# A change to a kernel

A Trainium2 kernel in raw Bass. Each change is traced through the code before it is run; then its result is given, and at the end why.

## The inputs

From the reference program:

~~~python
kernel_name = 'mk_cond_resid_d2_seqx_r8_51c48e'
~~~

The reference program's inputs, by name, type and shape:

~~~text
x: float32 [128, 32, 512]
itok_B_78_3631: int32 [128]
itok_B_6_15: int32 [128]
L0_cond_log_dt: float32 [32]
L0_cond_C: float32 [32, 64, 2]
L0_cond_log_A_real: float32 [32, 64]
L0_cond_A_imag: float32 [32, 64]
L0_cond_D: float32 [32]
L1_cond_base_weight: float32 [512, 512]
L1_cond_base_bias: float32 [512]
L1_cond_lora_A_w: float32 [32, 16, 512]
L1_cond_lora_B_w: float32 [32, 512, 16]
~~~

## The kernel

This version passes the check below. Parts that the changes do not touch are left out, as marked.

~~~python
import math
from contextlib import ExitStack
import concourse.bass as bass
from concourse import mybir
F32 = mybir.dt.float32
F32R = mybir.dt.float32r
I32 = mybir.dt.int32
ALU = mybir.AluOpType
ACT = mybir.ActivationFunctionType
P = 128
NB, NH, L = 128, 32, 512
NS = 64
LC = L // P
AD, R = 32, 16
NA, NC = 16, 32
NL = NA + NC
BT = P // NH
NT = NB // BT
BR = BT * R
PAD = P + L
assert NA * NC == L and 2 * NS == P and 2 * BR == P
INV_2PI = 1 / (2 * math.pi)
TWO_PI_HI = 6.28125
TWO_PI_LO = 2 * math.pi - TWO_PI_HI
TURN = 6.283185
SMALL_TURN = 6.283184
ROUND = 1.5 * 2.0 ** 23
# ... lines 28 to 30 left out
def expm1_terms(n):
    pts = [math.log(2) / 2 * math.cos((2 * i + 1) * math.pi / (2 * n)) for i in range(n)]
    div = [math.expm1(p) / p for p in pts]
    for j in range(1, n):
        for i in range(n - 1, j - 1, -1):
            div[i] = (div[i] - div[i - 1]) / (pts[i] - pts[i - j])
    poly = [div[-1]]
    for i in range(n - 2, -1, -1):
        poly = [(poly[k - 1] if k else 0.0) - (pts[i] * poly[k] if k < len(poly) else 0.0)
                for k in range(len(poly) + 1)]
        poly[0] += div[i]
    return poly
EXPM1 = expm1_terms(6)
GROUPS = ((0, 8), (8, 16), (16, 24), (24, 32))
G = 8
NG = len(GROUPS)
XS = 4
SS = 6
ZS = 4
KS = 2
XP = 2
XT = 4
TS = 2
YS = 4
BS = 4
OS = XS
AHEAD = 6
EARLY = NH - 2
EARLY_T = 2
NW = 4
PRE = 8
X_AT = {7: 8, 10: 9, 13: 10, 15: 11, 18: 12, 20: 13, 22: 14, 24: 15}
IDS_AT = 5
A_AT, B_AT, W_AT = {9: 0, 12: 1}, {17: 0, 19: 1}, {24: 0, 26: 1}
XT_AT = 30
SPLIT_A = {17: 0, 18: 1, 19: 2, 20: 3}
SPLIT_B = {23: 0, 24: 1, 25: 2, 26: 3}
SPLIT_W = {29: 0, 30: 1, 31: 2}
K_AFTER = {2: 7, 3: 14}
WARM_0, WARM_1 = 15, 2
MAGS_AT = {4: (24, 28), 5: (28, 32)}
STEPS_AT = {2: (4, 5, 6, 7, 8, 9), 3: (10, 11, 12, 13, 14, 15)}
QA = 2
BC = AD * R // NW
assert BC == P and G * (NA + NL) == L and NW == LC == XT and EARLY % XS == TS
def build(nc, x_conv, x_tile, params, table, d_row, length, ids_all, w_t, bias, a_t, b_rows, out):
    ctx = ExitStack()
    with ctx:
        def sb(name, shape, dt=F32):
            return ctx.enter_context(nc.sbuf_tensor(name, shape, dt))
        def pb(name, shape):
            return ctx.enter_context(nc.psum_tensor(name, shape, F32))
        def sem(name):
            return ctx.enter_context(nc.semaphore(name))
        k_pad = nc.dram_tensor("k_pad", (NH, PAD, 2), F32, kind="Internal").ap()
        b_tab = nc.dram_tensor("b_tab", (2 * AD * R, L), F32, kind="Internal").ap()
        par = sb("par", [P, 7, NH])
        tab = sb("tab", [P, NL + 3])
        dt = sb("dt", [P, NH])
        ea = sb("ea", [P, NH])
        zr = sb("zr", [P, NH])
        zi = sb("zi", [P, NH])
        th = sb("th", [P, NH])
        th_1 = sb("th_1", [P, NH])
        ez = sb("ez", [P, NH])
        rc = sb("rc", [P, 2, NH])
        rr = sb("rr", [P, 2, NH])
        ex = sb("ex", [P, 4, NH])
        ex_i = sb("ex_i", [P, NH], I32)
        an = sb("an", [P, 2, NH])
# ... lines 101 to 105 left out
        sm = sb("sm", [P, 8, NH])
        mag = sb("mag", [P, NH, NL])
        with nc.sbuf_tensor("work", [P, BS, G * (NA + NL)], F32) as work:
            pass
        b_hl = sb("b_hl", [P, BS, L], F32R)
        uu, vv, xx, sines = (work[:, n, :].rearrange("p (h l) -> p h l", h=G) for n in range(BS))
        g2 = work[:, 1, 0:G * 2 * NA].rearrange("p (h o a) -> p h o a", h=G, o=2)
# ... lines 113 to 131 left out
        ids = sb("ids", [P, NB + NT], I32)
        id_f = sb("id_f", [P, 2, NB + NT])
        b_idx = sb("b_idx", [P, NT], I32)
        ag = sb("ag", [P, TS, LC, 2, BT, R], F32R)
        own = sb("own", [BR, NH, BT])
        bias_sb = sb("bias_sb", [P, L])
# ... lines 138 to 141 left out
        h_m = sb("h_m", [BR, TS, P])
        h_hi = sb("h_hi", [P, TS, P], F32R)
        h_lo = sb("h_lo", [P, TS, P], F32R)
        o_sb = a_raw[:, :, :].rearrange("p a k -> p (a k)").rearrange("p (s l) -> p s l", s=OS)
# ... lines 146 to 149 left out
        h_ps = z_ps
        def y_bank(s):
            return (y_ps, k_ps)[s % YS // TS][:, s % TS, :]
        par_in, table_in, d_in, len_in, ids_in = (sem(n) for n in ("par_in", "table_in", "d_in", "len_in", "ids_in"))
        bias_in = sem("bias_in")
# ... lines 155 to 161 left out
        stored = [sem(f"stored{s}") for s in range(OS)]
        tab_hi_stored, tab_lo_stored = sem("tab_hi_stored"), sem("tab_lo_stored")
        k_stored, pad_stored, strip_begun = sem("k_stored"), sem("pad_stored"), sem("strip_begun")
        pool_step, dve_step = sem("pool_step"), sem("dve_step")
        pos_ready, zeroed, eye_ready, own_ready = (sem(n) for n in ("pos_ready", "zeroed", "eye_ready", "own_ready"))
        ea_ready, zr_ready, th_ready, rc_ready, rec_ready, ez_ready = (
            sem(n) for n in ("ea_ready", "zr_ready", "th_ready", "rc_ready", "rec_ready", "ez_ready"))
        scaled, mags, turn_ready, angle_ready, cs_ready, phased = (
            sem(n) for n in ("scaled", "mags", "turn_ready", "angle_ready", "cs_ready", "phased"))
        k_hi_put = sem("k_hi_put")
        reduced, sines_ready, factors, k_done, k_hi_done, k_lo_done = (
            sem(n) for n in ("reduced", "sines_ready", "factors", "k_done", "k_hi_done", "k_lo_done"))
        conv_done, z_masked = sem("conv_done"), sem("z_masked")
        x1_done, x1_early, xhi_early, xlo_early = (sem(n) for n in ("x1_done", "x1_early", "xhi_early", "xlo_early"))
        xc_hi_done, xc_lo_done = sem("xc_hi_done"), sem("xc_lo_done")
        w_eye, w_hi_done, w_split = sem("w_eye"), sem("w_hi_done"), sem("w_split")
        a_hi_done, a_split, ids_ready = sem("a_hi_done"), sem("a_split"), sem("ids_ready")
        gathered, act_gathered, idx_ready = (sem(n) for n in ("gathered", "act_gathered", "idx_ready"))
        xhi_done, xlo_done, tab_hi, tab_lo = sem("xhi_done"), sem("xlo_done"), sem("tab_hi"), sem("tab_lo")
        h_done, hb_done, hs_done, h2_done, hm_done, hhi_done, hlo_done = (
            sem(n) for n in ("h_done", "hb_done", "hs_done", "h2_done", "hm_done", "hhi_done", "hlo_done"))
        base_done, y_done, o_done = sem("base_done"), sem("y_done"), sem("o_done")
        def in_chunks(a):
            return a.rearrange("p (c n) -> p c n", c=LC)
        def z_rows(t, h0=0, h1=NH):
            return z_all[:, h0:h1, :, bass.ds(t * BT, BT)].rearrange("p h c b -> p c h b")
        def by_head(a, h0=0, h1=NH):
            return a.rearrange("p c (h b) -> p c h b", b=BT)[:, :, h0:h1, :]
        block = ctx.enter_context(nc.Block())
        @block.sync
        def _(sp):
            def load_pair(n):
                sp.dma_start(z_all[:, n * XP:(n + 1) * XP, :, :].rearrange("p h c b -> p h (c b)"),
                             x_conv[:, n * XP:(n + 1) * XP, :]).then_inc(x_landed[n], 16)
            def load_half(to, src, n, done):
                c = to.shape[1] // 2
                sp.dma_start(to[:, n * c:(n + 1) * c, :], src[:, n * c:(n + 1) * c, :]).then_inc(done[n], 16)
            def store_table(e, part, done):
                rows = b_tab[e * AD * R:(e + 1) * AD * R, :].rearrange("(p n) l -> p n l", n=NW)
                sp.dma_start(rows, part).then_inc(done, 16)
            sp.dma_start(par[:, :, :], params).then_inc(par_in, 16)
            sp.dma_start(tab[:, :], table).then_inc(table_in, 16)
            load_pair(0)
            load_pair(1)
# ... lines 206 to 208 left out
            def load_strip(h, s, j0, j1, done):
                src = bass.AP(tensor=k_pad.tensor, offset=k_pad.offset + 2 * (h * PAD + 1 + j0),
                              ap=[[2, P], [1, 2 * (j1 - j0)]])
                sp.dma_start(strip[:, s, j0:j1, :].rearrange("p l e -> p (l e)").bitcast(F32), src).then_inc(done, 16)
            def load_x_tile(t, s):
                sp.dma_start(x_t[:, s, :], x_tile[t]).then_inc(xt_landed[s], 16)
            sp.wait_ge(pad_stored, 16)
            for h in range(NH):
# ... lines 217 to 228 left out
                if h == IDS_AT:
                    sp.dma_start(ids[:, :], ids_all).then_inc(ids_in, 16)
                if h in A_AT:
                    load_half(a_raw, a_t, A_AT[h], a_in)
# ... lines 233 to 239 left out
            def store(t, s):
                sp.wait_ge(o_done, t + 1)
                rows_of = out.rearrange("(t b h) l -> t h b l", b=BT, h=NH)[bass.ds(t, 1), :, :, :]
                sp.dma_start(rows_of.rearrange("o h b l -> (o h) b l"), o_sb[:, s, :]).then_inc(stored[s], 16)
            def pass_tile(t, s):
                sp.wait_ge(xlo_done, t + (1 - XT))
                load_x_tile(t, s % XT)
                if not isinstance(t, int) or t >= AHEAD:
                    store(t - AHEAD, (s - AHEAD) % OS)
            load_x_tile(1, 1)
            store_table(0, b_hl[:, :, :].bitcast(F32), tab_hi_stored)
            store_table(1, b_lo, tab_lo_stored)
            sp.dma_start(bias_sb[:, :], bias.to_broadcast((P, L))).then_inc(bias_in, 16)
            load_x_tile(2, 2)
            load_x_tile(3, 3)
# ... lines 255 to 261 left out
            for n in range(2):
                cols = slice(n * L // 2, (n + 1) * L // 2)
                sp.wait_ge(o_done, NT + n)
                rows_of = out.rearrange("(t b h) l -> t h b l", b=BT, h=NH)[NT - 1:NT, :, :, cols]
                sp.dma_start(rows_of.rearrange("o h b l -> (o h) b l"), o_sb[:, OS - 1, cols]).then_inc(stored[OS - 1], 16)
            for s in range(OS):
                sp.wait_ge(stored[s], 16 * (NT // OS + s // (OS - 1)))
        @block.gpsimd
        def _(pool):
            steps = [0]
            def link(ins):
                steps[0] += 1
                ins.then_inc(pool_step, 1)
                pool.wait_ge(pool_step, steps[0])
            g = nc.gpsimd
            g.memset(zero[:, :], 0.0).then_inc(zeroed, 1)
# ... lines 278 to 280 left out
            g.affine_select(out=eye[:, :], in_=eye[:, :], compare_op=ALU.not_equal, fill=1.0,
                            base=0, pattern=[[-1, P]], channel_multiplier=1).then_inc(eye_ready, 1)
            pool.wait_ge(eye_ready, 1)
            ai = par[:, 1, :]
            turn = cs_x[:, 1, :]
            def twice(a):
                return a.unsqueeze(1).to_broadcast((P, 2, NH))
            pool.wait_ge(par_in, 16)
            pool.wait_ge(table_in, 16)
            link(g.tensor_scalar(par[:, 3:5, :], par[:, 3:5, :], tab[:, NL:NL + 1], None, ALU.mult))
            link(g.tensor_tensor(sm[:, 1, :], ai, ai, ALU.mult))
            link(g.tensor_tensor(sm[:, 6:8, :], par[:, 4:6, :], twice(ai), ALU.mult))
            pool.wait_ge(ea_ready, 1)
            link(g.tensor_tensor(sm[:, 0, :], ea[:, :], ea[:, :], ALU.mult))
            link(g.tensor_tensor(sm[:, 2, :], sm[:, 0, :], sm[:, 1, :], ALU.add))
# ... lines 296 to 298 left out
            link(g.tensor_tensor(mm[:, 0, 1, :], sm[:, 5, :], sm[:, 7, :], ALU.add))
            pool.wait_ge(th_ready, 1)
            g.tensor_scalar(rc[:, 1, :], th[:, :], -1.0, 1.0, ALU.mult, ALU.add).then_inc(rc_ready, 1)
            pool.wait_ge(rc_ready, 1)
            link(g.tensor_scalar(th_1[:, :], th[:, :], 1.0, 1.0, ALU.mult, ALU.add))
            pool.wait_ge(turn_ready, 1)
            link(g.tensor_scalar(an[:, 0, :], turn, -0.25, None, ALU.is_lt))
            link(g.tensor_scalar(an[:, 0, :], an[:, 0, :], -0.25, None, ALU.add))
            g.tensor_tensor(cs_x[:, 0, :], an[:, 0, :], turn, ALU.add).then_inc(angle_ready, 1)
            pool.wait_ge(rec_ready, 1)
            g.tensor_tensor(ez[:, :], th_1[:, :], rr[:, 1, :], ALU.mult).then_inc(ez_ready, 1)
            link(g.tensor_tensor(mm[:, 1, 1, :], sm[:, 6, :], sm[:, 4, :], ALU.subtract))
            link(g.tensor_tensor(mm[:, 1, 0, :], sm[:, 5, :], sm[:, 7, :], ALU.add))
            four = mm[:, :, :, :].rearrange("p o t h -> p (o t) h")
            g.tensor_tensor(four, four, rr[:, 0, :].unsqueeze(1).to_broadcast((P, 4, NH)), ALU.mult).then_inc(scaled, 1)
            pool.wait_ge(scaled, 1)
            pool.wait_ge(factors, 2)
            g.iota(pos, pattern=[[P, LC], [0, NB]], base=0, channel_multiplier=1).then_inc(pos_ready, 1)
            link(g.memset(own[:, :, :], 1.0))
            link(g.affine_select(out=own[:, :, :], in_=own[:, :, :], compare_op=ALU.is_ge, fill=0.0, base=0,
                                 pattern=[[0, NH], [-R, BT]], channel_multiplier=1))
            g.affine_select(out=own[:, :, :], in_=own[:, :, :], compare_op=ALU.is_ge, fill=0.0, base=R - 1,
                            pattern=[[0, NH], [R, BT]], channel_multiplier=-1).then_inc(own_ready, 1)
            pool.wait_ge(own_ready, 1)
            link(g.memset(h_lo[BR:P, :, :].bitcast(F32), 0.0))
            def split_w(n):
                pool.wait_ge(w_hi_done, n + 1)
                g.tensor_tensor(w_lo[:, n, :], w_sb[:, n, :], w_hi[:, n, :].bitcast(F32),
                                ALU.subtract).then_inc(w_split, 1)
            for n in range(NW):
                part = slice(n * AD // NW, (n + 1) * AD // NW)
                pool.wait_ge(a_hi_done, n + 1)
                g.tensor_tensor(a_hl[:, part, 1, :], a_raw[:, part, :], a_hl[:, part, 0, :].bitcast(F32),
                                ALU.subtract).then_inc(a_split, 1)
            pool.wait_ge(a_split, NW)
            for n in range(NW):
                pool.wait_ge(tab_hi, n + 1)
                g.tensor_tensor(b_lo[:, n, :], b_raw[:, n, :], b_hl[:, n, :].bitcast(F32),
                                ALU.subtract).then_inc(tab_lo, 1)
            def gather(t, s):
                for q in range(QA, BT):
                    i = pool.value_load(ids[0:1, t * BT + q:t * BT + q + 1], min_val=0, max_val=AD - 1)
                    src = a_hl[:, bass.ds(i, 1), :, :].bitcast(F32).rearrange("p o e (c r) -> p (o e) c r", c=LC)
                    last = g.tensor_copy(ag[:, s, :, :, q, :].rearrange("p c e r -> p e c r"), src)
                last.then_inc(gathered, 1)
            def gather_b(t):
                g.indirect_dma_start(out=b_hl[:, t % BS, :].bitcast(F32), out_offset=None, in_=b_tab,
                                     in_offset=bass.IndirectOffsetOnAxis(ap=b_idx[:, t:t + 1], axis=0)
                                     ).then_inc(b_landed[t % BS], 16)
            pool.wait_ge(ids_ready, 1)
            for t in range(TS):
                gather(t, t)
            def add_ones(c):
                pool.wait_ge(w_in[c // 2], 16)
                d = w_sb[:, c, c * P:(c + 1) * P]
                g.tensor_tensor(d, d, eye[:, :], ALU.add).then_inc(w_eye, 1)
            add_ones(0)
            add_ones(1)
            split_w(0)
            add_ones(2)
            add_ones(3)
            split_w(1)
            split_w(2)
            split_w(3)
            pool.wait_ge(idx_ready, 1)
            pool.wait_ge(tab_hi_stored, 16)
            pool.wait_ge(tab_lo_stored, 16)
            for t in range(NT):
                if t >= TS:
                    pool.wait_ge(h_done, t + (1 - TS))
                    gather(t, t % TS)
                if t >= BS:
                    pool.wait_ge(y_done, t + (1 - BS))
                gather_b(t)
        @block.scalar
        def _(act):
            def split_w(n):
                act.wait_ge(w_eye, n + 1)
                act.activation(w_hi[:, n, :], w_sb[:, n, :], ACT.Copy).then_inc(w_hi_done, 1)
            def split_x(h):
                act.wait_ge(x_landed[h // XP], 16)
                if h >= XS:
                    act.wait_ge(conv_done, h + 1 - XS)
                act.activation(xp[:, h % XS, :, 0, :], z_all[:, h, :, :], ACT.Copy).then_inc(xc_hi_done, 1)
            def group_sines(k):
                n = GROUPS[k][1] - GROUPS[k][0]
                act.wait_ge(reduced, k + 1)
                act.activation(sines[:, 0:n, :], xx[:, 0:n, :], ACT.Sin, scale=TURN).then_inc(sines_ready, 1)
# ... lines 387 to 414 left out
            def magnitudes(h0, h1):
                for h in range(h0, h1):
                    act.activation(mag[:, h, :], tab[:, 0:NL], ACT.Exp, scale=zr[:, h:h + 1]).then_inc(mags, 1)
            magnitudes(*GROUPS[0])
            act.wait_ge(angle_ready, 1)
# ... lines 420 to 431 left out
            for h in range(XS, NH):
# ... lines 433 to 441 left out
                if h in SPLIT_B:
                    n = SPLIT_B[h]
                    act.wait_ge(b_in[n // 2], 16)
                    act.wait_ge(factors, 2 * NG)
                    act.activation(b_hl[:, n, :], b_raw[:, n, :], ACT.Copy).then_inc(tab_hi, 1)
                if h in SPLIT_A:
                    n = SPLIT_A[h]
# ... lines 449 to 453 left out
            def gather(t, s):
                for q in range(QA):
                    i = act.value_load(ids[0:1, bass.ds(t * BT + q, 1)], min_val=0, max_val=AD - 1)
                    src = a_hl[:, bass.ds(i, 1), :, :].bitcast(F32).rearrange("p o e (c r) -> p (o e) c r", c=LC)
                    for e in range(2):
                        last = act.activation(ag[:, s, :, e, q, :], src[:, e, :, :], ACT.Copy)
                last.then_inc(act_gathered, 1)
            def x1_hi(t, s, first):
                act.wait_ge(x1_done, t + 1)
                if not first:
                    act.wait_ge(base_done, t + (1 - XS))
                act.activation(xp[:, s % XS, :, 0, :], in_chunks(x_t[:, s % XT, :]), ACT.Copy).then_inc(xhi_done, 1)
            def h_down(t, b):
                act.wait_ge(h_done, t + 1)
                act.activation(h_b[:, b, :], h_ps[BR:P, b, 0:2 * P], ACT.Copy).then_inc(hb_done, 1)
            def h_rounded(t, b, first):
                act.wait_ge(hm_done, t + 1)
                if not first:
                    act.wait_ge(y_done, t + (1 - TS))
                for o in (0, BR):
                    act.activation(h_hi[o:o + BR, b, :], h_m[:, b, :], ACT.Copy).then_inc(hhi_done, 1)
            def step(i, s):
                known, b = isinstance(i, int), (s + 1) % TS
                if not known or i + 3 < NT:
                    x1_hi(i + 3, s + 3, known and i + 3 < XS)
                h_down(i + 1, b)
                if not known or i + 3 < NT:
                    gather(i + 3, b)
                h_rounded(i + 1, b, known and i + 1 < TS)
            act.wait_ge(ids_ready, 1)
            act.wait_ge(a_split, NW)
            def part_rounded(t, h0, h1, done):
                act.activation(by_head(xp[:, t, :, 0, :], h0, h1), by_head(in_chunks(x_t[:, t, :]), h0, h1),
                               ACT.Copy).then_inc(done, 1)
# ... lines 488 to 508 left out
        def _(dve):
            steps = [0]
            def link(ins):
                steps[0] += 1
                ins.then_inc(dve_step, 1)
                dve.wait_ge(dve_step, steps[0])
            V = nc.vector
            def exp(dst, x):
                c, k, r, q = (ex[:, n, :] for n in range(4))
                link(V.tensor_scalar(c, x, -87.3, 88.0, ALU.max, ALU.min))
                link(V.tensor_scalar(k, c, LOG2_E, ROUND, ALU.mult, ALU.add))
                link(V.tensor_scalar(k, k, -ROUND, None, ALU.add))
                link(V.scalar_tensor_tensor(r, k, -LN2_HI, c, ALU.mult, ALU.add))
                link(V.scalar_tensor_tensor(r, k, -LN2_LO, r, ALU.mult, ALU.add))
                link(V.tensor_scalar(ex_i[:, :], k, 127.0, 2.0 ** 23, ALU.add, ALU.mult))
                link(V.tensor_scalar(q, r, EXPM1[-1], None, ALU.mult))
                for term in EXPM1[-2::-1]:
                    link(V.scalar_tensor_tensor(q, q, term, r, ALU.add, ALU.mult))
                return V.scalar_tensor_tensor(dst, q, 1.0, ex_i[:, :].bitcast(F32), ALU.add, ALU.mult)
# ... lines 528 to 534 left out
            def small_angles():
                k, a = an[:, 0, :], an[:, 1, :]
                link(V.tensor_scalar(k, zi[:, :], INV_2PI, ROUND, ALU.mult, ALU.add))
                link(V.tensor_scalar(k, k, -ROUND, None, ALU.add))
                link(V.scalar_tensor_tensor(a, k, -TWO_PI_HI, zi[:, :], ALU.mult, ALU.add))
                link(V.scalar_tensor_tensor(a, k, -TWO_PI_LO, a, ALU.mult, ALU.add))
                V.tensor_scalar(cs_x[:, 1, :], a, INV_2PI, None, ALU.mult).then_inc(turn_ready, 1)
                dve.wait_ge(turn_ready, 1)
            turn = cs_x[:, 1, :]
            def coefficients():
                dve.wait_ge(cs_ready, 1)
                dve.wait_ge(ez_ready, 1)
                link(V.tensor_tensor(cs[:, :, :], cs[:, :, :], ez[:, :].unsqueeze(1).to_broadcast((P, 2, NH)), ALU.mult))
                link(V.tensor_scalar(cs[:, 0, :], cs[:, 0, :], 1.0, None, ALU.add))
                dve.wait_ge(scaled, 1)
                link(V.tensor_tensor(cs_m[:, :, :, :], cs[:, :, :].unsqueeze(1).to_broadcast((P, 2, 2, NH)), mm[:, :, :, :],
                                     ALU.mult))
                link(V.tensor_tensor(ct[:, :, :], cs_m[:, :, 0, :], cs_m[:, :, 1, :], ALU.add))
            def k_low(k):
                n, s = GROUPS[k][1] - GROUPS[k][0], k % KS
                dve.wait_ge(k_hi_done, k + 1)
                V.tensor_tensor(k_sb[:, s, 0:n, :, 1], k_ps[0:NA, s, 0:n * NC].rearrange("a (h c) -> a h c", c=NC),
                                k_hi[:, 0:n, :].bitcast(F32), ALU.subtract).then_inc(k_lo_done, 1)
            def group(k):
# ... lines 559 to 562 left out
                def wide(a, m):
                    return a[:, h0:h1].unsqueeze(2).to_broadcast((P, n, m))
                def turns():
                    link(V.tensor_tensor(u[:, :, NA:NA + NL], wide(turn, NL), lag, ALU.mult))
                def phases():
                    c = u[:, :, 2 * NA:NA + NL]
                    V.tensor_scalar(u[:, :, 0:NA], u[:, :, NA:2 * NA], -0.25, None, ALU.add).then_inc(phased, 1)
                    V.tensor_scalar(c, c, tab[:, NL + 1:NL + 2], None, ALU.add).then_inc(phased, 1)
                    dve.wait_ge(phased, 2 * (k + 1))
                def whole():
                    link(V.tensor_scalar(v, u, ROUND, -ROUND, ALU.add, ALU.add))
                def fraction():
                    if k:
                        dve.wait_ge(sines_ready, k)
                    V.tensor_tensor(x, u, v, ALU.subtract).then_inc(reduced, 1)
                def multiply():
                    dve.wait_ge(sines_ready, k + 1)
                    if k >= KS:
                        dve.wait_ge(k_done, k + 1 - KS)
                    both = ct[:, :, h0:h1].rearrange("p o h -> p h o").unsqueeze(3).to_broadcast((P, n, 2, NA))
                    link(V.tensor_tensor(g2[:, 0:n, :, :], sines[:, 0:n, 0:2 * NA].rearrange("p h (o a) -> p h o a", o=2),
                                         both, ALU.mult))
                    link(V.tensor_tensor(gg[:, s, 0:n, :], g2[:, 0:n, 0, :], g2[:, 0:n, 1, :], ALU.add))
                def scale():
                    dve.wait_ge(mags, h1)
                    V.tensor_tensor(gg[:, s, 0:n, :], gg[:, s, 0:n, :], mag[:, h0:h1, 0:NA], ALU.mult).then_inc(factors, 1)
                    V.tensor_tensor(ee[:, s, 0:n, :], sines[:, 0:n, 2 * NA:NA + NL], mag[:, h0:h1, NA:NL],
                                    ALU.mult).then_inc(factors, 1)
                return [turns, phases, whole, fraction, multiply, scale]
            def adapter_ids():
                dve.wait_ge(ids_in, 16)
                row_c = tab[:, NL + 2:NL + 3]
                link(V.tensor_copy(id_f[:, 1, :], ids[:, :]))
                link(V.tensor_scalar(id_f[:, 0, :], id_f[:, 1, :], 0.0, float(AD), ALU.is_lt, ALU.mult))
                link(V.tensor_tensor(id_f[:, 1, :], id_f[:, 1, :], id_f[:, 0, :], ALU.add))
                link(V.tensor_scalar(id_f[:, 0, :], id_f[:, 1, :], 0.0, float(AD - 1), ALU.max, ALU.min))
                V.tensor_copy(ids[:, :], id_f[:, 0, :]).then_inc(ids_ready, 1)
                dve.wait_ge(ids_ready, 1)
                V.tensor_scalar(b_idx[:, :], ids[:, NB:NB + NT], float(R), row_c, ALU.mult,
                                ALU.add).then_inc(idx_ready, 1)
            def masks():
                dve.wait_ge(pos_ready, 1)
                dve.wait_ge(len_in, 16)
                link(V.tensor_tensor(mask[:, :, :], pos,
                                     len_sb[:, :].unsqueeze(1).to_broadcast((P, LC, NB)), ALU.is_lt))
            def remainder(h):
                dve.wait_ge(xc_hi_done, h + 1)
                V.tensor_tensor(xp[:, h % XS, :, 1, :], z_all[:, h, :, :], xp[:, h % XS, :, 0, :].bitcast(F32),
                                ALU.subtract).then_inc(xc_lo_done, 1)
            def head(h, b0=0, b1=NB):
                dve.wait_ge(conv_done, h + 1)
                V.tensor_tensor(z_all[:, h, :, b0:b1], in_chunks(z_ps[:, h % ZS, :])[:, :, b0:b1], mask[:, :, b0:b1],
                                ALU.mult).then_inc(z_masked, 1)
# ... lines 616 to 641 left out
            for h in range(XS, NH):
# ... lines 643 to 649 left out
                if h == 20:
                    adapter_ids()
            def x1_of(t, s, lap):
                dve.wait_ge(xt_landed[s % XT], 16 * (lap + 1))
                xt = by_head(in_chunks(x_t[:, s % XT, :]))
                V.tensor_tensor(xt, xt, z_rows(t), ALU.add).then_inc(x1_done, 1)
            def x1_remainder(t, s):
                dve.wait_ge(xhi_done, t + 1)
                V.tensor_tensor(xp[:, s % XS, :, 1, :], in_chunks(x_t[:, s % XT, :]),
                                xp[:, s % XS, :, 0, :].bitcast(F32), ALU.subtract).then_inc(xlo_done, 1)
            def h_masked(t, b):
                dve.wait_ge(hb_done, t + 1)
                V.tensor_tensor(h_s[:, b, :], h_ps[0:BR, b, 0:2 * P], h_b[:, b, :], ALU.add).then_inc(hs_done, 1)
                dve.wait_ge(hs_done, t + 1)
                V.tensor_tensor(h_s[:, b, 0:P], h_s[:, b, 0:P], h_s[:, b, P:2 * P], ALU.add).then_inc(h2_done, 1)
                dve.wait_ge(h2_done, t + 1)
                V.tensor_tensor(h_m[:, b, :], h_s[:, b, 0:P], own[:, :, :].rearrange("p h b -> p (h b)"),
                                ALU.mult).then_inc(hm_done, 1)
            def h_remainder(t, b):
                dve.wait_ge(hhi_done, 2 * t + 2)
                V.tensor_tensor(h_lo[0:BR, b, :], h_m[:, b, :], h_hi[0:BR, b, :].bitcast(F32),
                                ALU.subtract).then_inc(hlo_done, 1)
            def step(i, s, lap):
                known = isinstance(i, int)
                def there(t):
                    return not known or 0 <= t < NT
                if known and i == NT - 2:
                    h_masked(i + 1, (s + 1) % TS)
                if there(i - 1):
                    dve.wait_ge(y_done, i)
                    if known and i == 1:
                        dve.wait_ge(tab_lo_stored, 16)
                        dve.wait_ge(bias_in, 16)
                    if not known or i - 1 >= OS:
                        dve.wait_ge(stored[(s - 1) % OS], 16 * (lap + (s - 1) // OS))
                    if known and i == NT:
                        for n in range(2):
                            cols = slice(n * L // 2, (n + 1) * L // 2)
                            dve.wait_ge(y_done, NT + n)
                            V.tensor_tensor(o_sb[:, OS - 1, cols], y_bank(YS - 1 + n)[:, 0:L // 2], bias_sb[:, cols],
                                            ALU.add).then_inc(o_done, 1)
                    else:
                        V.tensor_tensor(o_sb[:, (s - 1) % OS, :], y_bank(s - 1), bias_sb[:, :],
                                        ALU.add).then_inc(o_done, 1)
                if there(i + 4):
                    x1_of(i + 4, s + 4, lap + (s + 4) // XT)
                if there(i + 1) and not (known and i == NT - 2):
                    h_masked(i + 1, (s + 1) % TS)
                if there(i + 3):
                    x1_remainder(i + 3, s + 3)
                if there(i + 1):
                    h_remainder(i + 1, (s + 1) % TS)
            def part_of_x1(t, h0, h1, done):
                xt = by_head(in_chunks(x_t[:, t, :]), h0, h1)
                V.tensor_tensor(xt, xt, z_rows(t, h0, h1), ALU.add).then_inc(done, 1)
            def part_of_remainder(t, h0, h1, done):
                V.tensor_tensor(by_head(xp[:, t, :, 1, :], h0, h1), by_head(in_chunks(x_t[:, t, :]), h0, h1),
                                by_head(xp[:, t, :, 0, :].bitcast(F32), h0, h1), ALU.subtract).then_inc(done, 1)
            for h in range(NH - XS, EARLY):
                head(h)
            dve.wait_ge(z_masked, EARLY)
            dve.wait_ge(xt_landed[0], 16)
            part_of_x1(0, 0, EARLY, x1_early)
            dve.wait_ge(xt_landed[1], 16)
# ... lines 714 to 743 left out
        def _(pe):
            def keep_warm(n):
                for _ in range(n):
                    nc.tensor.matmul(y_ps[:, 0, :], xp[:, 0, 0, 0, :], xp[:, 0, :, 0, :], start=True, stop=True)
            def group(k):
                (h0, h1), s = GROUPS[k], k % KS
                pe.wait_ge(factors, 2 * (k + 1))
                if k >= KS:
                    pe.wait_ge(k_lo_done, k + 1 - KS)
                for i in range(h1 - h0):
                    nc.tensor.matmul(k_ps[0:NA, s, i * NC:(i + 1) * NC], gg[:, s, i, :], ee[:, s, i, :],
                                     start=(i == 0), stop=False)
                nc.tensor.matmul(k_ps[0:NA, s, 0:(h1 - h0) * NC:NC], row0[:, :], d_sb[:, h0:h1],
                                 start=False, stop=True).then_inc(k_done, 1)
            def head(h):
                if h == 0:
                    pe.wait_ge(strip_begun, 16)
                else:
                    pe.wait_ge(strip_landed[h % SS], 16 * (h // SS + 1))
                pe.wait_ge(xc_lo_done, h + 1)
                if h >= ZS:
                    pe.wait_ge(z_masked, h + 1 - ZS)
                terms = [(m, t, e) for m in range(LC) for t, e in ((0, 0), (0, 1), (1, 0))]
                for n, (m, t, e) in enumerate(terms):
                    if h == 0 and (m, t, e) == (LC // 2, 0, 0):
                        pe.wait_ge(strip_landed[0], 16)
                    last = nc.tensor.matmul(z_ps[:, h % ZS, m * P:L], strip[:, h % SS, m * P:(m + 1) * P, t],
                                            xp[:, h % XS, 0:LC - m, e, :], start=(n == 0), stop=(n == len(terms) - 1))
                last.then_inc(conv_done, 1)
            pe.wait_ge(d_in, 16)
            pe.wait_ge(zeroed, 2)
            group(0)
            pe.wait_ge(xc_hi_done, 1)
            keep_warm(WARM_0)
            group(1)
# ... lines 779 to 784 left out
            def tile_h(t, s, first):
                pe.wait_ge(gathered, t + 1)
                pe.wait_ge(act_gathered, t + 1)
                pe.wait_ge(xlo_done, t + 1)
                if first:
                    pe.wait_ge(xlo_early, t + 1)
                else:
                    pe.wait_ge(hs_done, t + (1 - TS))
                for c in range(LC):
                    last = nc.tensor.matmul(h_ps[:, s % TS, 0:2 * P],
                                            ag[:, s % TS, c, :, :, :].rearrange("p e b r -> p (e b r)"),
                                            xp[:, s % XS, c, :, :].rearrange("p e n -> p (e n)"),
                                            start=(c == 0), stop=(c == LC - 1))
                last.then_inc(h_done, 1)
            def tile_base(t, s, first):
                if not first:
                    pe.wait_ge(o_done, t + (1 - YS))
                terms = [(c, e, w) for c in range(LC) for e, w in ((0, w_hi), (0, w_lo), (1, w_hi))]
                for n, (c, e, w) in enumerate(terms):
                    last = nc.tensor.matmul(y_bank(s), xp[:, s % XS, c, e, :], w[:, c, :],
                                            start=(n == 0), stop=False)
                last.then_inc(base_done, 1)
            def first_tile():
                pe.wait_ge(xhi_early, 1)
                pe.wait_ge(xhi_done, 1)
                for c in range(LC):
                    pe.wait_ge(w_hi_done, c + 1)
                    nc.tensor.matmul(y_bank(0), xp[:, 0, c, 0, :], w_hi[:, c, :], start=(c == 0), stop=False)
                pe.wait_ge(xlo_early, 1)
                pe.wait_ge(xlo_done, 1)
                for c in range(LC):
                    nc.tensor.matmul(y_bank(0), xp[:, 0, c, 1, :], w_hi[:, c, :], start=False, stop=False)
                tile_h(0, 0, True)
                for c in range(LC):
                    pe.wait_ge(w_split, c + 1)
                    last = nc.tensor.matmul(y_bank(0), xp[:, 0, c, 0, :], w_lo[:, c, :], start=False, stop=False)
                last.then_inc(base_done, 1)
            def tile_b(t, s, lap):
                b = s % TS
                pe.wait_ge(b_landed[s % BS], 16 * (lap + 1))
                pe.wait_ge(hlo_done, t + 1)
                nc.tensor.matmul(y_bank(s), h_hi[:, b, :], b_hl[:, s % BS, :], start=False, stop=False)
                nc.tensor.matmul(y_bank(s), h_lo[:, b, :], b_hl[:, s % BS, :],
                                 start=False, stop=True).then_inc(y_done, 1)
            pe.wait_ge(z_masked, EARLY)
            first_tile()
            for t in range(OS):
                tile_h(t + 1, t + 1, t + 1 < TS)
                tile_base(t + 1, t + 1, t + 1 < YS)
                tile_b(t, t, 0)
            with pe.Fori(1, NT // OS - 1) as lap:
                for s in range(OS):
                    t = lap * OS + s
                    tile_h(t + 1, s + 1, False)
                    tile_base(t + 1, s + 1, False)
                    tile_b(t, s, lap)
            def last_half(n):
                y = y_bank(YS - 1 + n)[:, 0:L // 2]
                cols = slice(n * L // 2, (n + 1) * L // 2)
                pe.wait_ge(o_done, NT - YS + n)
                terms = [(c, e, w) for c in range(LC) for e, w in ((0, w_hi), (0, w_lo), (1, w_hi))]
                for k, (c, e, w) in enumerate(terms):
                    nc.tensor.matmul(y, xp[:, (NT - 1) % XS, c, e, :], w[:, c, cols], start=(k == 0), stop=False)
            def last_b(n):
                y, b = y_bank(YS - 1 + n)[:, 0:L // 2], (NT - 1) % TS
                cols = slice(n * L // 2, (n + 1) * L // 2)
                pe.wait_ge(b_landed[BS - 1], 16 * (NT // BS))
                pe.wait_ge(hlo_done, NT)
                nc.tensor.matmul(y, h_hi[:, b, :], b_hl[:, BS - 1, cols], start=False, stop=False)
                nc.tensor.matmul(y, h_lo[:, b, :], b_hl[:, BS - 1, cols], start=False, stop=True).then_inc(y_done, 1)
            for t in range(NT - OS, NT - 2):
                tile_h(t + 1, t + 1, False)
                if t == NT - 1 - TS:
                    tile_h(NT - 1, NT - 1, False)
                tile_base(t + 1, t + 1, False)
                tile_b(t, t, NT // OS - 1)
            last_half(0)
            tile_b(NT - 2, NT - 2, NT // OS - 1)
            last_b(0)
            last_half(1)
            last_b(1)
def kernel(**inputs):
    import numpy as np
    import concourse.bacc as bacc
    from concourse.bass_utils import run_bass_kernel_spmd
    g = {k: np.asarray(v) for k, v in inputs.items()}
    def both(a):
        return np.concatenate([a.T, a.T], axis=0)
    c = g["L0_cond_C"]
    c_0 = np.concatenate([c[..., 0].T, c[..., 1].T], axis=0)
    c_1 = np.concatenate([c[..., 1].T, c[..., 0].T], axis=0)
    params = np.stack([both(g["L0_cond_log_A_real"]), both(g["L0_cond_A_imag"]), c_0, c_1, c_1, c_0,
                       np.broadcast_to(g["L0_cond_log_dt"][None, :], (P, NH))], axis=1)
    table = np.zeros((P, NL + 3), np.float32)
    table[:, 0:NL] = np.concatenate([NC * np.arange(NA), np.arange(NC)])
    table[:, NL] = np.repeat((1.0, -1.0), NS)
    table[:, NL + 1] = np.repeat((-0.25, 0.0), NS)
    table[:, NL + 2] = AD * R * (np.arange(P) // BR) + np.arange(P) % R
    ids = g["itok_B_6_15"]
    arrays = {
        "x_conv": g["x"].reshape(NB, NH, LC, P)[..., ::-1].transpose(3, 1, 2, 0).reshape(P, NH, L),
        "x_tile": g["x"].reshape(NT, BT, NH, LC, P).transpose(0, 4, 3, 2, 1).reshape(NT, P, L),
        "params": params,
        "table": table,
        "d_row": g["L0_cond_D"].reshape(1, NH),
        "length": np.broadcast_to(g["itok_B_78_3631"].reshape(1, NB), (P, NB)),
        "ids_all": np.concatenate([np.broadcast_to(ids, (P, NB)), np.broadcast_to(
            ids.reshape(1, NT, BT, 1), (2, NT, BT, R)).transpose(0, 2, 3, 1).reshape(P, NT)], axis=1),
        "w_t": g["L1_cond_base_weight"].T.reshape(LC, P, L).transpose(1, 0, 2),
        "bias": g["L1_cond_base_bias"].reshape(1, L),
        "a_t": g["L1_cond_lora_A_w"].reshape(AD, R, LC, P).transpose(3, 0, 2, 1).reshape(P, AD, LC * R),
        "b_rows": g["L1_cond_lora_B_w"].transpose(0, 2, 1).reshape(P, NW, L),
    }
    arrays = {k: np.ascontiguousarray(v) for k, v in arrays.items()}
    nc = bacc.Bacc("TRN2", target_bir_lowering=False, num_devices=1)
    args = [nc.dram_tensor(k, a.shape, mybir.dt.from_np(a.dtype), kind="ExternalInput").ap()
            for k, a in arrays.items()]
    args.append(nc.dram_tensor("out", (NB * NH, L), F32, kind="ExternalOutput").ap())
# ... lines 903 to 906 left out
~~~

## The check

Each version is built for the chip and then run in the instruction-level simulator with its race detector on. The run must end, and the outputs must be finite and agree with the reference within bounds. A version can fail by a data race, a semaphore race, a deadlock, NaN or inf, wrong values, a read of memory that it has not written, or a refusal by the build. The simulator fills memory that was never written with NaN and refuses most reads of bytes that still belong to an earlier tile.

## Change 1, to the kernel above

~~~diff
--- before.py
+++ after.py
@@ -85,7 +85,7 @@
         k_pad = nc.dram_tensor("k_pad", (NH, PAD, 2), F32, kind="Internal").ap()
         b_tab = nc.dram_tensor("b_tab", (2 * AD * R, L), F32, kind="Internal").ap()
         par = sb("par", [P, 7, NH])
-        tab = sb("tab", [P, NL + 3])
+        tab = sb("tab", [P, NL + 4])
         dt = sb("dt", [P, NH])
         ea = sb("ea", [P, NH])
         zr = sb("zr", [P, NH])
@@ -181,6 +181,11 @@
         h_done, hb_done, hs_done, h2_done, hm_done, hhi_done, hlo_done = (
             sem(n) for n in ("h_done", "hb_done", "hs_done", "h2_done", "hm_done", "hhi_done", "hlo_done"))
         base_done, y_done, o_done = sem("base_done"), sem("y_done"), sem("o_done")
+        hhi_used, lo_zeroed = sem("hhi_used"), sem("lo_zeroed")
+        def lo_half(t, s):
+            last = isinstance(t, int) and t == NT - 1
+            o = s % 2 * BR
+            return slice(o, o + BR), (s // 2 + last) % TS
         def in_chunks(a):
             return a.rearrange("p (c n) -> p c n", c=LC)
         def z_rows(t, h0=0, h1=NH):
@@ -320,7 +325,6 @@
             g.affine_select(out=own[:, :, :], in_=own[:, :, :], compare_op=ALU.is_ge, fill=0.0, base=R - 1,
                             pattern=[[0, NH], [R, BT]], channel_multiplier=-1).then_inc(own_ready, 1)
             pool.wait_ge(own_ready, 1)
-            link(g.memset(h_lo[BR:P, :, :].bitcast(F32), 0.0))
             def split_w(n):
                 pool.wait_ge(w_hi_done, n + 1)
                 g.tensor_tensor(w_lo[:, n, :], w_sb[:, n, :], w_hi[:, n, :].bitcast(F32),
@@ -360,7 +364,7 @@
             split_w(1)
             split_w(2)
             split_w(3)
-            pool.wait_ge(idx_ready, 1)
+            pool.wait_ge(idx_ready, 2)
             pool.wait_ge(tab_hi_stored, 16)
             pool.wait_ge(tab_lo_stored, 16)
             for t in range(NT):
@@ -370,6 +374,12 @@
                 if t >= BS:
                     pool.wait_ge(y_done, t + (1 - BS))
                 gather_b(t)
+            pool.wait_ge(gathered, NT)
+            pool.wait_ge(y_done, NT - 4)
+            g.memset(h_lo[BR:P, 1, :].bitcast(F32), 0.0).then_inc(lo_zeroed, 1)
+            pool.wait_ge(lo_zeroed, 1)
+            pool.wait_ge(y_done, NT - 2)
+            g.memset(h_lo[0:BR, 0, :].bitcast(F32), 0.0).then_inc(lo_zeroed, 1)
         @block.scalar
         def _(act):
             def split_w(n):
@@ -469,7 +479,7 @@
             def h_rounded(t, b, first):
                 act.wait_ge(hm_done, t + 1)
                 if not first:
-                    act.wait_ge(y_done, t + (1 - TS))
+                    act.wait_ge(hhi_used, t + (1 - TS))
                 for o in (0, BR):
                     act.activation(h_hi[o:o + BR, b, :], h_m[:, b, :], ACT.Copy).then_inc(hhi_done, 1)
             def step(i, s):
@@ -591,15 +601,15 @@
                 return [turns, phases, whole, fraction, multiply, scale]
             def adapter_ids():
                 dve.wait_ge(ids_in, 16)
-                row_c = tab[:, NL + 2:NL + 3]
                 link(V.tensor_copy(id_f[:, 1, :], ids[:, :]))
                 link(V.tensor_scalar(id_f[:, 0, :], id_f[:, 1, :], 0.0, float(AD), ALU.is_lt, ALU.mult))
                 link(V.tensor_tensor(id_f[:, 1, :], id_f[:, 1, :], id_f[:, 0, :], ALU.add))
                 link(V.tensor_scalar(id_f[:, 0, :], id_f[:, 1, :], 0.0, float(AD - 1), ALU.max, ALU.min))
                 V.tensor_copy(ids[:, :], id_f[:, 0, :]).then_inc(ids_ready, 1)
                 dve.wait_ge(ids_ready, 1)
-                V.tensor_scalar(b_idx[:, :], ids[:, NB:NB + NT], float(R), row_c, ALU.mult,
-                                ALU.add).then_inc(idx_ready, 1)
+                for o in range(2):
+                    V.tensor_scalar(b_idx[:, o::2], ids[:, NB + o:NB + NT:2], float(R), tab[:, NL + 2 + o:NL + 3 + o],
+                                    ALU.mult, ALU.add).then_inc(idx_ready, 1)
             def masks():
                 dve.wait_ge(pos_ready, 1)
                 dve.wait_ge(len_in, 16)
@@ -665,32 +675,37 @@
                 dve.wait_ge(h2_done, t + 1)
                 V.tensor_tensor(h_m[:, b, :], h_s[:, b, 0:P], own[:, :, :].rearrange("p h b -> p (h b)"),
                                 ALU.mult).then_inc(hm_done, 1)
-            def h_remainder(t, b):
+            def h_remainder(t, s):
+                b, (rows, pair) = s % TS, lo_half(t, s)
                 dve.wait_ge(hhi_done, 2 * t + 2)
-                V.tensor_tensor(h_lo[0:BR, b, :], h_m[:, b, :], h_hi[0:BR, b, :].bitcast(F32),
+                V.tensor_tensor(h_lo[rows, pair, :], h_m[:, b, :], h_hi[0:BR, b, :].bitcast(F32),
                                 ALU.subtract).then_inc(hlo_done, 1)
+            def evict(i, s, lap, ago):
+                dve.wait_ge(y_done, i + (1 - ago))
+                if not isinstance(i, int) or i - ago >= OS:
+                    dve.wait_ge(stored[(s - ago) % OS], 16 * (lap + (s - ago) // OS))
+                V.tensor_tensor(o_sb[:, (s - ago) % OS, :], y_bank(s - ago), bias_sb[:, :], ALU.add).then_inc(o_done, 1)
             def step(i, s, lap):
                 known = isinstance(i, int)
                 def there(t):
                     return not known or 0 <= t < NT
                 if known and i == NT - 2:
                     h_masked(i + 1, (s + 1) % TS)
-                if there(i - 1):
-                    dve.wait_ge(y_done, i)
-                    if known and i == 1:
-                        dve.wait_ge(tab_lo_stored, 16)
-                        dve.wait_ge(bias_in, 16)
-                    if not known or i - 1 >= OS:
-                        dve.wait_ge(stored[(s - 1) % OS], 16 * (lap + (s - 1) // OS))
-                    if known and i == NT:
-                        for n in range(2):
-                            cols = slice(n * L // 2, (n + 1) * L // 2)
-                            dve.wait_ge(y_done, NT + n)
-                            V.tensor_tensor(o_sb[:, OS - 1, cols], y_bank(YS - 1 + n)[:, 0:L // 2], bias_sb[:, cols],
-                                            ALU.add).then_inc(o_done, 1)
-                    else:
-                        V.tensor_tensor(o_sb[:, (s - 1) % OS, :], y_bank(s - 1), bias_sb[:, :],
+                if known and i == 2:
+                    dve.wait_ge(tab_lo_stored, 16)
+                    dve.wait_ge(bias_in, 16)
+                if known and i == NT:
+                    dve.wait_ge(stored[OS - 1], 16 * (NT // OS - 1))
+                    for n in range(2):
+                        cols = slice(n * L // 2, (n + 1) * L // 2)
+                        dve.wait_ge(y_done, NT + n)
+                        V.tensor_tensor(o_sb[:, OS - 1, cols], y_bank(YS - 1 + n)[:, 0:L // 2], bias_sb[:, cols],
                                         ALU.add).then_inc(o_done, 1)
+                elif known and i == NT - 1:
+                    evict(i, s, lap, 1)
+                elif s % 2 == 0 and there(i - 1):
+                    evict(i, s, lap, 2)
+                    evict(i, s, lap, 1)
                 if there(i + 4):
                     x1_of(i + 4, s + 4, lap + (s + 4) // XT)
                 if there(i + 1) and not (known and i == NT - 2):
@@ -698,7 +713,7 @@
                 if there(i + 3):
                     x1_remainder(i + 3, s + 3)
                 if there(i + 1):
-                    h_remainder(i + 1, (s + 1) % TS)
+                    h_remainder(i + 1, s + 1)
             def part_of_x1(t, h0, h1, done):
                 xt = by_head(in_chunks(x_t[:, t, :]), h0, h1)
                 V.tensor_tensor(xt, xt, z_rows(t, h0, h1), ALU.add).then_inc(done, 1)
@@ -823,9 +838,17 @@
                 b = s % TS
                 pe.wait_ge(b_landed[s % BS], 16 * (lap + 1))
                 pe.wait_ge(hlo_done, t + 1)
-                nc.tensor.matmul(y_bank(s), h_hi[:, b, :], b_hl[:, s % BS, :], start=False, stop=False)
-                nc.tensor.matmul(y_bank(s), h_lo[:, b, :], b_hl[:, s % BS, :],
-                                 start=False, stop=True).then_inc(y_done, 1)
+                nc.tensor.matmul(y_bank(s), h_hi[:, b, :], b_hl[:, s % BS, :],
+                                 start=False, stop=False).then_inc(hhi_used, 1)
+                if isinstance(t, int) and t == NT - 2:
+                    pe.wait_ge(lo_zeroed, 1)
+                    nc.tensor.matmul(y_bank(s), h_lo[:, lo_half(t, s)[1], :], b_hl[:, s % BS, :],
+                                     start=False, stop=True).then_inc(y_done, 1)
+                elif s % 2:
+                    for q in (s - 1, s):
+                        rows, pair = lo_half(q, q)
+                        nc.tensor.matmul(y_bank(q), h_lo[rows, pair, :], b_hl[rows, q % BS, :],
+                                         start=False, stop=True).then_inc(y_done, 1)
             pe.wait_ge(z_masked, EARLY)
             first_tile()
             for t in range(OS):
@@ -850,8 +873,9 @@
                 cols = slice(n * L // 2, (n + 1) * L // 2)
                 pe.wait_ge(b_landed[BS - 1], 16 * (NT // BS))
                 pe.wait_ge(hlo_done, NT)
+                pe.wait_ge(lo_zeroed, 2)
                 nc.tensor.matmul(y, h_hi[:, b, :], b_hl[:, BS - 1, cols], start=False, stop=False)
-                nc.tensor.matmul(y, h_lo[:, b, :], b_hl[:, BS - 1, cols], start=False, stop=True).then_inc(y_done, 1)
+                nc.tensor.matmul(y, h_lo[:, lo_half(NT - 1, NT - 1)[1], :], b_hl[:, BS - 1, cols], start=False, stop=True).then_inc(y_done, 1)
             for t in range(NT - OS, NT - 2):
                 tile_h(t + 1, t + 1, False)
                 if t == NT - 1 - TS:
@@ -875,11 +899,12 @@
     c_1 = np.concatenate([c[..., 1].T, c[..., 0].T], axis=0)
     params = np.stack([both(g["L0_cond_log_A_real"]), both(g["L0_cond_A_imag"]), c_0, c_1, c_1, c_0,
                        np.broadcast_to(g["L0_cond_log_dt"][None, :], (P, NH))], axis=1)
-    table = np.zeros((P, NL + 3), np.float32)
+    table = np.zeros((P, NL + 4), np.float32)
     table[:, 0:NL] = np.concatenate([NC * np.arange(NA), np.arange(NC)])
     table[:, NL] = np.repeat((1.0, -1.0), NS)
     table[:, NL + 1] = np.repeat((-0.25, 0.0), NS)
     table[:, NL + 2] = AD * R * (np.arange(P) // BR) + np.arange(P) % R
+    table[:, NL + 3] = AD * R * (1 - np.arange(P) // BR) + np.arange(P) % R
     ids = g["itok_B_6_15"]
     arrays = {
         "x_conv": g["x"].reshape(NB, NH, LC, P)[..., ::-1].transpose(3, 1, 2, 0).reshape(P, NH, L),
~~~

### Trace

1. Hunks, in order.
- `tab` grows from NL+3 to NL+4 columns.
- New semaphores `hhi_used` and `lo_zeroed`; new helper `lo_half(t, s)`.
- Pool: the initial memset of `h_lo[BR:P]` goes; `idx_ready` is awaited at 2.
- Pool tail: memsets of `h_lo[BR:P, 1]` and `h_lo[0:BR, 0]`.
- ACT `h_rounded`: waits on `hhi_used` instead of `y_done`.
- DVE `adapter_ids`: two strided writes of `b_idx`.
- DVE `h_remainder`: new row half and slot. `evict` handles tiles in pairs at even steps.
- PE `tile_b`: the low matmul of an even tile moves behind the next tile's high matmul, with K=64. Tile 30 and `last_b` stay full height.
- Host: table column NL+3.

2. Constants: NT=32, BR=64, TS=2, and OS=XS=YS=BS=4. The table adds 4 bytes per partition, and the DMA of `table` has the same new width.

3. Gather rows. Column NL+2 gives partitions 0–63 offset 0 (high rows) and 64–127 offset 512 (low rows). Column NL+3 gives the reverse. `b_idx[:, o::2]` and `ids[:, NB + o:NB + NT:2]` each have 16 elements, so even tiles use the first column and odd tiles the second. `h_hi` holds the same 64 values in both halves, so the full matmul is h_hi times (high + low) in either order. The low factor must meet high rows: an even tile uses rows 0–63, an odd one rows 64–127. `o = s % 2 * BR` agrees. Both index writes are counted by `idx_ready`, 2, before any gather.

4. Slots of `h_lo`. Tiles 0,1 use slot 0; 2,3 slot 1; 4,5 slot 0. In the PE loop s is 0..3, and DVE's s+1 may be 4: 4//2%2=0, the slot of tile 4k+4. Tiles 28,29 use slot 0. Tile 30 uses 15%2=1, rows 0–63. Tile 31 uses (15+1)%2=0, rows 64–127. PE's `lo_half(NT - 1, NT - 1)` gives the same slot.

5. Does DVE overwrite `h_lo` before PE has read it? At step i it writes tile i+1, whose place was last read by tile i-3, so `y_done` i-2 is needed. An even step has waited for i in `evict`; an odd step inherits i-1. Tile 31 replaces tile 29, needing 30; step 30 runs `evict(..., 1)` with `y_done` 30 first. Ordered everywhere.

6. Uninitialised rows: tile 1's pair reads `h_lo[0:64, 0]` and `h_lo[64:128, 0]`, written for tiles 0 and 1, with `hlo_done` 2 awaited. Only tiles 30 and 31 read whole columns. Rows 64–127 of slot 1 last belonged to tile 27, and the first memset waits `y_done` 28. Rows 0–63 of slot 0 belonged to tile 28, and the second waits 30. PE waits `lo_zeroed` 1 and 2 respectively. The concurrent DVE writes for tiles 30 and 31 are on the other partition half. A single incrementing engine makes `lo_zeroed` unambiguous, with a wait between its increments.

7. Can the tail deadlock? Pool reaches the first memset after `gather_b(31)`, which needs `y_done` 28, met by tile_b(27). The second needs 30, met by tile_b(29). Neither needs tile_b(30) or `last_b`, so no cycle.

8. `h_hi` reuse. `h_rounded(t)` waits `hhi_used` t-1, meaning tile t-2's high matmul completed; nothing else on PE reads that slot. DVE also reads it in `h_remainder(t-2)`. PE waited `hlo_done` t-1 before the matmul that raises `hhi_used`, so that read is also finished. Tile 31 needs 30, and tiles 0..29 supply it.

9. Steady state on PE: order is tile_h(t+1), tile_base(t+1), tile_b(t). First: tile_b(0) raises only `hhi_used`; tile_b(1) raises `y_done` to 2. DVE step 2 then evicts tiles 0 and 1. tile_base(4), issued before tile_b(3), needs `o_done` 1, available. Middle: tile_base(12) needs `o_done` 9; tile 8 is evicted at step 10, needing at most `y_done` 9, and tile_b(9) precedes tile_base(12). tile_base(13) needs `o_done` 10, same step. tile_b(11) needs `hlo_done` 12 from step 10, which waits `y_done` 10 from tile_b(9). No cycle.

10. DMA side. `gather_b(t)` needs `y_done` t-3; gather_b(6) needs 3, given by tile_b(3), which uses only gathers 0..3. The wait still covers both matmul reads of the replaced slot. For stores, pass_tile(10) stores tile 4, needing `o_done` 5; step 6 does that before its own x1_of(10). In a lap with s=0, tile 4·lap-2 waits `stored[2]` for 16·(lap-1), the prior store count.

11. Waits lost with the old per-step `y_done`. `x1_remainder` writes `xp` after `xhi_done`, and ACT had waited `base_done`, behind which both PE readers lie. `h_m` reuse is covered by `hhi_done` in `h_remainder`; `h_b` reuse by `hs_done` through PE's `tile_h`. The `bias_in` and `tab_lo_stored` waits move to step 2, as the first `o_sb` write does. The DVE call lines are left out; the verdict relies on s having i's parity, which the slot formulas require.

12. Last tiles. Step 30 evicts 28 and 29; step 31 evicts 30 with `y_done` 31. Step 32 waits `stored[3]` at 112 (seven stores, tiles 3..27) and `y_done` 32 and 33. Increments are 31 plus two. `last_half(0)` needs `o_done` 28 for bank 3, and `last_half(1)` needs 29 for bank 0, from step 30 after tile_b(29). These counts close.

13. Row tiles and banks. The two K=64 matmuls use rows 0 and 64 with both operands starting there. The Trainium skill's tensor engine page permits those starts and says matmuls complete in program order. Its PSUM page warns that different row tiles writing one bank × quadrant collide. Here q=s-1 and q=s go to different banks of `y_bank`. The full-height high matmul into bank s has K=128 and the low one K=64, so they are not row tiles of one tiling mode, the case that page measured. Each bank holds one open accumulation group, and each group's start comes from `tile_base`, `first_tile` or, for tile 31, `last_half`; postponed low matmuls only add.

14. Operand legality: DVE writes `h_lo` at partition 64 from two inputs both at quadrant 0, so the hang rule for differing input quadrants does not apply. The outputs are SBUF fp32r of 64 partitions, and the Pool memsets touch SBUF only.

15. Forecast: the riskiest access is the full-column read of `h_lo` for tiles 30 and 31, closed by `pe.wait_ge(lo_zeroed, 1)` and `pe.wait_ge(lo_zeroed, 2)`. Remaining doubt is the left-out DVE driver lines and the treatment of K=64 fp32r tiles. No fault was found, so the version should pass.

Verdict before the run: it passes the check (chance of passing: 85 in 100).

### Result

The version passed the check. It also gave the right result on a Trainium2 chip.

## Why change 1 passed

A near version failed with a data race:

~~~text
RaceCondition: Serialization hazard (Pool instruction with Q7 core 4 writing SBUF partitions 64-79 then Pool instruction with Q7 core 0 writing SBUF partitions 64-79): the earlier instruction is Pool instruction #143 and engine Pool is only synchronized with Pool instructions through #137 when the current instruction issues; two Q7 cores both reading, or both writing, the same 16 SBUF partitions at the same time can corrupt data and hang the Pool engine (seen on trn2 hardware). Make the Pool engine wait for the earlier instruction's completion before it issues the current one.
Earlier instruction:
[cut]
~~~

From that version to this one:

~~~diff
--- before.py
+++ after.py
@@ -375,6 +375,8 @@
                     pool.wait_ge(y_done, t + (1 - BS))
                 gather_b(t)
+            pool.wait_ge(gathered, NT)
             pool.wait_ge(y_done, NT - 4)
             g.memset(h_lo[BR:P, 1, :].bitcast(F32), 0.0).then_inc(lo_zeroed, 1)
+            pool.wait_ge(lo_zeroed, 1)
             pool.wait_ge(y_done, NT - 2)
             g.memset(h_lo[0:BR, 0, :].bitcast(F32), 0.0).then_inc(lo_zeroed, 1)
~~~

The place most easily broken is the new Pool tail. `g.memset(h_lo[BR:P, 1, :].bitcast(F32), 0.0)` starts at partition 64, so its core 0 writes partitions 64-79. The copies in `gather` write `ag` from partition 0, so there core 4 writes 64-79. Byte ranges differ, yet two cores write the same 16 partitions.

The Q7 cores of a Pool compute instruction are counted from its operand's start partition, so by the message Pool must wait for the earlier instruction's completion. The Trainium skill's GPSIMD page adds that program order on Pool does not hold the cores to each other.

The near version lacked `pool.wait_ge(gathered, NT)`. Its message names core 4, then core 0, on 64-79, with instruction #143 unawaited and Pool synchronised only through #137. The operands are cut, but of the printed Pool instructions in that version only this memset starts at partition 64, and the compute instructions just before it are the gather copies from partition 0, so they form the pair. The awaits on `y_done` did not give Pool that synchronisation in the checker's account.

Here each of the 32 gathers increments `gathered` once, so a count of 32 covers the last copy. The second added line, `pool.wait_ge(lo_zeroed, 1)`, separates two memsets whose partition halves are disjoint; its omission alone is not run. The full-column reads for tiles 30 and 31 are covered by `lo_zeroed` 1 and 2.

The trace in hindsight. The forecast was right. Steps 3 to 12 decided it: row halves, slots, reuse and counts recount correctly. The gap is Pool's neighbours: step 6 treats the wait on `lo_zeroed` and the `y_done` waits, and step 14 only says the memsets touch SBUF, but no step quotes `pool.wait_ge(gathered, NT)` or compares the memset's cores with the gather's. So the real risk was not closed. Step 11 rested on left-out DVE driver lines. The result settles both doubts of step 15, the driver and the K=64 fp32r tiles, for the simulator; the correct result on the chip supports the same for that run.

To carry over. When a Pool instruction is added whose operand starts at another partition than the Pool instructions before it, map the cores from each start partition and check for a Pool wait on the earlier one's completion, even if the tensors differ.
